# A change to a kernel

A Trainium2 kernel in raw Bass. Each change is traced through the code before it is run; then its result is given, and at the end why.

## The inputs

From the reference program:

~~~python
kernel_name = 'mk_seq_preln_d4_jaxref_r8_b746d8'
~~~

The reference program's inputs, by name, type and shape:

~~~text
L0_attn_x: float32 [8, 512, 128]
L0_attn_ln_gamma: float32 [128]
L0_attn_ln_beta: float32 [128]
L0_attn_w_qkv: float32 [128, 384]
L0_attn_b_qkv: float32 [384]
L0_attn_w_out: float32 [128, 128]
L0_attn_b_out: float32 [128]
L0_ffn_Wg: float32 [16, 128]
L0_ffn_bias_corr: float32 [16]
L0_ffn_W1: float32 [16, 64, 128]
L0_ffn_W2: float32 [16, 128, 64]
L0_ffn_Ws1: float32 [128, 128]
L0_ffn_Ws2: float32 [128, 128]
L1_attn_Wq: float32 [128, 128]
L1_attn_bq: float32 [128]
L1_attn_Wk: float32 [128, 128]
L1_attn_bk: float32 [128]
L1_attn_Wv: float32 [128, 128]
L1_attn_bv: float32 [128]
L1_attn_Wp: float32 [128, 128]
L1_attn_bp: float32 [128]
L1_ffn_Wqkv: float32 [384, 128]
L1_ffn_bqkv: float32 [384]
L1_ffn_Wo: float32 [128, 128]
L1_ffn_bo: float32 [128]
L1_ffn_g1: float32 [128]
L1_ffn_be1: float32 [128]
L1_ffn_g2: float32 [128]
L1_ffn_be2: float32 [128]
L1_ffn_Wg: float32 [8, 128]
L1_ffn_W1: float32 [8, 128, 512]
L1_ffn_b1: float32 [8, 512]
L1_ffn_W2: float32 [8, 512, 128]
L1_ffn_b2: float32 [8, 128]
L2_attn_W_in: float32 [128, 512]
L2_attn_conv_w: float32 [256, 4]
L2_attn_conv_b: float32 [256]
L2_attn_W_x: float32 [256, 33]
L2_attn_w_dt: float32 [256]
L2_attn_b_dt: float32 [256]
L2_attn_A_log: float32 [256, 16]
L2_attn_D: float32 [256]
L2_attn_W_out: float32 [256, 128]
L2_ffn_gate_w: float32 [8, 128]
L2_ffn_expert_bias: float32 [8]
L2_ffn_w_up: float32 [8, 512, 128]
L2_ffn_w_down: float32 [8, 128, 512]
L3_attn_Wq: float32 [128, 128]
L3_attn_bq: float32 [128]
L3_attn_Wk: float32 [128, 128]
L3_attn_bk: float32 [128]
L3_attn_Wv: float32 [128, 128]
L3_attn_bv: float32 [128]
L3_attn_Wo: float32 [128, 128]
L3_ffn_Wr: float32 [8, 128]
L3_ffn_A: float32 [8, 64, 128]
L3_ffn_Bw: float32 [8, 128, 64]
~~~

## The kernel

This version passes the check below. Parts that the changes do not touch are left out, as marked.

~~~python
from contextlib import ExitStack
import concourse.bass as bass
import numpy as np
from concourse import mybir
F32 = mybir.dt.float32
BF16, I32 = mybir.dt.bfloat16, mybir.dt.int32
ALU = mybir.AluOpType
ACT = mybir.ActivationFunctionType
AX = mybir.AxisListType
P = 128
B, T, C = 8, 512, 128
NT = T // P
H, HD = 16, 8
GH = 4
NG = H // GH
# ... lines 16 to 23 left out
DEEP = 12
# ... lines 25 to 34 left out
SB, SH, SD = 8, 4, 32
# ... lines 36 to 117 left out
def build(nc, x, pa, pb, pc, pd, pk, pkb, w1e, w2e, wa3, wb3, unused, out):
    top = ExitStack()
    with top:
# ... lines 121 to 136 left out
        back = [Tally(top.enter_context(nc.semaphore(f"back_{i}"))) for i in range(4)]
        memory = {}
        def buffers(ctx, tag, whole=True, words=ROOM):
            names = {"y": [P, NT, C], "h": [P, NT, C], "base": [P, NT, C], "hT": [P, T],
# ... lines 141 to 167 left out
        def run_lanes(lanes):
            with nc.Block() as block:
                @block.vector
                def _(dve):
                    take_turns(lanes("vector", dve))
                @block.gpsimd
                def _(gp):
                    take_turns(lanes("gpsimd", gp))
                @block.scalar
                def _(act):
                    take_turns(lanes("scalar", act))
                @block.sync
                def _(sp):
                    take_turns(lanes("sync", sp))
                @block.tensor
                def _(pe):
                    take_turns(lanes("tensor", pe))
# ... lines 185 to 231 left out
            dve.wait_ge(st.rstd, n)
            for j in range(NT):
                i = dve.tensor_scalar(dst[:, j, :], src[:, j, :], mom[:, j, 0:1], rstd[:, j:j + 1],
                                      ALU.subtract, ALU.mult)
            return i
        def norm_gpsimd(st, gp, t=0.0):
            st.norms["gpsimd"] += 1
            yield t + 1.0
            gp.wait_ge(st.moments, st.norms["gpsimd"])
            st.chain["gpsimd"](gp, gp.tensor_scalar(st.buf["veps"][:, :], st.buf["mom"][:, :, 1], EPS, None, ALU.add))
            gp.tensor_tensor(st.buf["rstd"][:, :], st.buf["veps"][:, :], mhalf[:, :], ALU.pow).then_inc(st.rstd, 1)
        def turn(pe, src, bank):
            for j in range(NT):
                i = pe.transpose(bank[:, j * P:(j + 1) * P], src[:, j, :], ident)
            return i
        def tiles(bank):
            return bank.rearrange("p (t c) -> p t c", t=NT)
        def rep(piece):
            return piece.unsqueeze(1).broadcast_to([P, NT, C])
        def attention_all(tag, xres, w, scale, causal=False, keep=None, corners=False, swapped=None, double=None, bo=None,
                          load=None, store=None, mixed=None, gated=None):
            wq, wk, wv, wo, bq, bk, bv = w
            with ExitStack() as ctx:
                def room(name, shape, dt=F32):
                    return sb(ctx, tag + name, shape, dt)
                Qs, Ks = room("Qs", [P, 4, H // 2, T], BF16), room("Ks", [P, 4, H // 2, T], BF16)
                vaug, prob = room("vaug", [P, 3, NT, H, 32]), room("prob", [P, DEEP, T])
                q32, r32 = room("q32", [P, 2, T]), room("r32", [P, 2, T])
                ro = room("ro", [P, 2, T]) if swapped else None
                parts, last_one = room("parts", [P, 3, 2, T], BF16), room("last_one", [P, 1])
                h, base = room("h", [P, NT, C]), room("base", [P, 3, NT, C])
                hT, hT2, oT, onorm = room("hT", [P, T]), room("hT2", [P, T]), room("oT", [P, T]), room("onorm", [P, NT, C])
                stats, mom, small = room("stats", [P, NT, 6]), room("mom", [P, NT, 2]), room("small", [P, 2, 4, NT])
                mixed_in = room("mixed_in", [P, 2, 4, NT, C]) if mixed else None
                stats2, mom2, small2 = room("stats2", [P, 2, NT, 6]), room("mom2", [P, 2, NT, 2]), room("small2", [P, 2, 2, NT])
                if gated:
                    wr, wup, wdown, out_view = gated
                    ly, lhT, lmid = room("ly", [P, NT, C]), room("lhT", [P, T]), room("lmid", [P, T])
                    lstats, lmom, lsmall = room("lstats", [P, NT, 6]), room("lmom", [P, NT, 2]), room("lsmall", [P, 4, NT])
                    lg, lcol, picks = room("lg", [P, 6, E8]), room("lcol", [P, 16]), room("picks", [P, 2, 4], I32)
                    up, down = room("up", [P, 2, P]), room("down", [P, 2, C])
                mx, negm, rden = room("mx", [P, 2, 16]), room("negm", [16, 2, P], BF16), room("rden", [P, 2, NT, GH, 2])
                select = prob[:, DEEP // 2:, :].rearrange("p a t -> p (a t)").bitcast(BF16).rearrange(
                    "p (n i h m) -> p n i h m", n=2, i=3, h=H // 2)
                flat = banks.rearrange("p a b t -> p (a b) t")
                raw = Qs[:, 2:4].rearrange("p b h t -> p (b h t)").bitcast(F32)[:, 0:width(PACK_KB)]
                M, Sc, V = flat[:, 0:4, :].rearrange("p (e k) t -> p e k t", e=2), flat[:, 4:7, :], flat[:, 7, :]
                used = {}
                def S(name):
                    if name not in used:
                        used[name] = pool[len(used)]
                    return used[name]
                links = {"vector": Chain(S("vector_chain")), "gpsimd": Chain(S("gpsimd_chain"))}
                first_query = [P * kt if causal else 0 for kt in range(NT)]
                keys = [P * (j + 1) if causal else T for j in range(NT)]
                NGB = B * NG
                lead_in = LEAD_IN + (4 if swapped else 0)
                def begin(b):
                    return 64.0 * b - lead_in
                early = begin(0) + (20.5 if mixed else 14.0)
                def max_at(g, c):
                    return 16.0 * g + 2 * c - DEPTH
                m_at = {("max", g, c): max_at(g, c) for g in range(NGB) for c in range(8)}
                m_at.update({("oturn", g): 32 * g + 38.2 for g in range(NGB // 2)})
                m_at.update({("v", b): begin(b) + 24.2 for b in range(B)})
                m_at.update({("out", b): 64 * b + 78.2 for b in range(B)})
                s_at = {("score", n): n - n % 2 + 0.3 + 0.01 * (n % 2) for n in range(64 * B)}
                s_at.update({("neg", g): max_at(g + 1, 0) + 0.6 for g in range(NGB)})
                places = [("place", pair, n) for pair in range(H // 2) for n in range(2)]
                s_at.update({u: 0.1 * i - 28.5 if i < 4 else 2.0 * (i - 4) - 26.6 for i, u in enumerate(places)})
                s_at.update({("turn", b): begin(b) + 12.7 for b in range(B)})
                names = ("q", "qs", "k", "ks") if swapped else ("q", "k")
                for n, name in enumerate(names):
                    s_at.update({(name, b): begin(b) + 16.7 + 2.0 * n for b in range(B)})
                s_at.update({("oback", b): 64 * b + 74.7 for b in range(B)})
                if gated:
                    s_at.update({("lturn", b): 64 * b + 112.7 for b in range(B)})
                    m_at.update({("logits", b): 64 * b + 119.3 for b in range(B)})
                    s_at.update({("mid", b): 64 * b + 141.7 for b in range(B)})
                    m_at.update({("lout", b): 64 * b + 149.2 for b in range(B)})
                m_place = {u: i for i, u in enumerate(sorted(m_at, key=lambda u: m_at[u]))}
                s_place = {u: i for i, u in enumerate(sorted(s_at, key=lambda u: s_at[u]))}
                assert len(set(m_at.values())) == len(m_at) and len(set(s_at.values())) == len(s_at)
                def m_bank(u):
                    return M[:, m_place[u] % 2]
                def s_bank(u):
                    return Sc[:, s_place[u] % 3, :]
                def m_free(pe, u):
                    if m_place[u] >= 2:
                        pe.wait_ge(S("m_read"), m_place[u] - 1)
                def s_free(pe, u):
                    if s_place[u] >= 3:
                        pe.wait_ge(S("s_read"), s_place[u] - 2)
                def m_wait(eng, u):
                    eng.wait_ge(S("m_written"), m_place[u] + 1)
                def s_wait(eng, u):
# ... lines 328 to 330 left out
                def s_done(eng, u):
                    eng.wait_ge(S("s_read"), s_place[u] + 1)
                def m_mark(u):
                    return m_at[u] + 1.0
                def s_mark(u):
                    return s_at[u] + 1.0
                def wait_grouped(eng, batches):
                    for n in range(4):
                        eng.wait_ge(S("grouped_%d" % n), 96 * (batches - 1))
                def value_halves(kt):
                    q0 = first_query[kt]
                    return [(q0, T)] if T - q0 <= 256 else [(q0, (q0 + T) // 2), ((q0 + T) // 2, T)]
                def tri_table(name, lo):
                    return kb(name)[lo:lo + HALF, :]
                def vector_maxima(dve):
                    for g in range(NGB):
                        for c in range(8):
                            u = ("max", g, c)
                            yield m_mark(u)
                            m_wait(dve, u)
# ... lines 351 to 363 stand in the diff
                    for g in range(NGB // 2):
                        b, own = divmod(g, NG // 2)
                        u = ("oturn", g)
                        yield m_mark(u)
                        m_wait(dve, u)
                        if own == 0 and b:
                            s_wait(dve, ("oback", b - 1))
                        o4 = m_bank(u)[:, 0, :].rearrange("p (t h w) -> p t h w", t=NT, h=GH)[:, :, :, 0:2 * (HD + 1)]
                        o4 = o4.rearrange("p t h (s w) -> p t h s w", s=2)
                        link(dve, dve.reciprocal(rden[:, g % 2], o4[:, :, :, :, HD]))
                        for n in range(2):
                            c0 = own * 64 + n * 32
                            i = dve.tensor_tensor(onorm[:, :, c0:c0 + 32].rearrange("p t (h d) -> p t h d", h=GH),
                                                  o4[:, :, :, n, 0:HD],
                                                  rden[:, g % 2, :, :, n].unsqueeze(3).broadcast_to([P, NT, GH, HD]), ALU.mult)
                        i.then_inc(S("m_read"), 1)
                def vector_first(dve):
                    link = links["vector"]
                    yield begin(0) + 1.0
                    link(dve, dve.memset(select.rearrange("p n i h m -> p (n i h m)").bitcast(F32), 0.0))
                    for n in range(2):
                        for term, own in enumerate(TERMS):
                            i = dve.tensor_copy(
                                select[:, n, own[n]].rearrange("p h (s c d) -> p h s c d", s=2, d=HD)[:, :, :, term, :],
# ... lines 388 to 395 left out
                    for n, (name, swap) in enumerate((("q", "qs"), ("k", "ks"))):
                        yield s_mark((swap if swapped else name, 0)) + 0.2
                        own, rest = q32[:, n, :], r32[:, n, :]
                        if swapped:
                            s_done(dve, (swap, 0))
# ... lines 401 to 409 left out
                        else:
                            s_done(dve, (name, 0))
# ... lines 412 to 415 left out
                def vector_batch(dve, b):
# ... lines 417 to 433 left out
                    if b >= 3:
                        dve.wait_ge(S("av_done"), 16 * (b - 2))
                    for n in range(4):
                        at, h0 = n % 2 * (HD + 1), GH * n
                        i = dve.tensor_tensor(
                            vaug[:, b % 3, :, h0:h0 + GH, at:at + HD],
                            tiles(m_bank(("v", b))[:, 0, :])[:, :, HD * h0:HD * (h0 + GH)].rearrange("p j (h d) -> p j h d", h=GH),
                            bv[:, HD * h0:HD * (h0 + GH)].rearrange("p (h d) -> p h d", h=GH).unsqueeze(1).broadcast_to(
# ... lines 442 to 446 left out
                    dve.tensor_tensor(xres[:, b, :, :], base[:, b % 3, :, :], tiles(m_bank(("out", b))[:, 0, :]),
                                      ALU.add).then_inc(S("m_read"), 1)
                def vector_gated(dve):
                    link = links["vector"]
                    for b in range(B):
# ... lines 452 to 469 left out
                        link(dve, dve.tensor_tensor(eq, logits, m1.broadcast_to([P, E8]), ALU.is_equal))
                        link(dve, dve.tensor_tensor(v, eq, kc("ramp8"), ALU.mult))
                        link(dve, dve.tensor_reduce(place[:, 0:1], v, AX.X, ALU.max))
                        link(dve, dve.tensor_tensor(eq, v, place[:, 0:1].broadcast_to([P, E8]), ALU.is_equal))
# ... lines 474 to 478 left out
                        link(dve, dve.tensor_tensor(eq, second, m2.broadcast_to([P, E8]), ALU.is_equal))
# ... lines 480 to 488 left out
                        if b:
                            s_done(dve, ("mid", b - 1))
# ... lines 491 to 512 left out
                def scalar_gated(act):
                    for b in range(B):
# ... lines 515 to 527 left out
                        act.activation(lhT[:, :], s_bank(("lturn", b)), ACT.Copy).then_inc(S("s_read"), 1)
# ... lines 529 to 538 left out
                        act.activation(lmid[:, :], s_bank(("mid", b)), ACT.Copy, scale=lcol[:, 12:13]).then_inc(S("s_read"), 1)
                def tensor_gated(pe):
                    for b in range(B):
                        yield s_at["lturn", b]
                        s_free(pe, ("lturn", b))
                        pe.wait_ge(S("l_normed"), b + 1)
                        turn(pe, ly, s_bank(("lturn", b))).then_inc(S("s_written"), 1)
                        yield m_at["logits", b]
                        m_free(pe, ("logits", b))
                        s_done(pe, ("lturn", b))
                        pe.matmul(m_bank(("logits", b))[:, 0, 0:E8], lhT[:, 0:1].broadcast_to([P, P]), wr,
                                  start=True, stop=True).then_inc(S("m_written"), 1)
                        yield s_at["mid", b]
                        s_free(pe, ("mid", b))
                        pe.wait_ge(S("l_loaded_%d" % (b % 2)), 64 * (b // 2 + 1))
                        pe.matmul(s_bank(("mid", b)), up[:, b % 2, :], lhT[:, :], start=True, stop=True).then_inc(S("s_written"), 1)
                        yield m_at["lout", b]
                        m_free(pe, ("lout", b))
                        s_done(pe, ("mid", b))
# ... lines 558 to 650 left out
                def gpsimd_set(gp):
# ... lines 652 to 654 left out
                    def values(n):
                        link(gp, gp.memset(vaug[:, n, :, :, :], 0.0))
                        ones = vaug[:, n].rearrange("p j (g s h) w -> p (j g) s h w", g=2, s=2)
# ... lines 658 to 676 left out
                def gpsimd_batch(gp, b):
# ... lines 678 to 703 left out
                    if swapped and b:
                        cos, sin = (swapped[n].unsqueeze(1).broadcast_to([P, 2, T]) for n in (4, 5))
                        yield t + 25.0
                        s_done(gp, ("ks", b))
# ... lines 708 to 710 left out
                    if b:
# ... lines 712 to 714 left out
                        else:
                            s_done(gp, ("k", b))
# ... lines 717 to 726 left out
                        gp.wait_ge(S("mid_ready"), b)
                        gp.tensor_tensor(parts[:, 2], r32[:, :, :], parts[:, 1], ALU.subtract).then_inc(S("low_ready"), 1)
                    yield t + 100.0
                    if b >= 3:
                        m_done(gp, ("out", b - 3))
                    own = base[:, b % 3]
                    if double:
                        for j in range(NT):
                            i = gp.tensor_scalar(own[:, j, :], x[:, j, :], nmean[:, j:j + 1], rstd[:, j:j + 1], ALU.add, ALU.mult)
                        link(gp, i)
                        link(gp, gp.tensor_tensor(own, own, x, ALU.add))
                        i = gp.tensor_tensor(own, own, rep(bo), ALU.add)
                    elif bo is not None:
                        i = gp.tensor_tensor(own, x, rep(bo), ALU.add)
                    else:
                        i = gp.tensor_copy(own, x)
                    i.then_inc(S("base_ready"), 1)
                def scalar_core(act):
                    for n in range(64 * B):
                        u, kt = ("score", n), n % 16 // GH
                        yield s_mark(u)
                        if n >= DEEP and n % 4 == 0:
                            act.wait_ge(S("av_done"), (n - DEEP) // 4 + 1)
                        s_wait(act, u)
                        act.activation(prob[:, n % DEEP, first_query[kt]:T], s_bank(u)[:, first_query[kt]:T],
                                       ACT.Exp, scale=scale).then_inc(S("s_read"), 1)
                def scalar_negs(act):
                    for g in range(NGB):
                        u = ("neg", g)
                        yield s_mark(u)
                        if g >= 2:
                            act.wait_ge(S("negmax_placed"), 32 * (g - 1))
                        s_wait(act, u)
                        act.activation(negm[:, g % 2, :], s_bank(u)[0:16, 0:P], ACT.Copy, scale=-1.0).then_inc(S("s_read"), 1)
                def scalar_places(act):
                    for u in places:
                        _, pair, n = u
                        yield s_mark(u)
                        s_wait(act, u)
                        if u == places[0]:
                            act.wait_ge(S("selected"), 2)
                        if n:
                            act.activation(Ks[:, 0, pair, :], s_bank(u), ACT.Identity, bias=last_one[:, 0:1]).then_inc(S("s_read"), 1)
                        else:
                            act.activation(Qs[:, 0, pair, :], s_bank(u), ACT.Copy).then_inc(S("s_read"), 1)
                def scalar_values(act):
                    for g in range(NGB // 2):
                        yield 32 * g + 36.0
                        act.wait_ge(S("av_done"), 8 * (g + 1))
                        if g:
                            m_wait(act, ("oturn", g - 1))
                        act.activation(oT[:, :], V, ACT.Copy).then_inc(S("av_taken"), 1)
                def scalar_batch(act, b):
                    yield s_mark(("turn", b))
                    s_wait(act, ("turn", b))
                    if b:
                        m_wait(act, ("v", b - 1))
                    if double:
                        act.activation(hT[:, :], s_bank(("turn", b)), ACT.Identity, bias=double[1],
                                       scale=double[0]).then_inc(S("s_read"), 1)
                    else:
                        act.activation(hT[:, :], s_bank(("turn", b)), ACT.Copy).then_inc(S("s_read"), 1)
                    targets = {"q": (q32, 0, bq), "k": (q32, 1, bk)}
                    if swapped:
                        targets.update(qs=(ro, 0, swapped[2]), ks=(ro, 1, swapped[3]))
                    for name in names:
                        to, n, bias = targets[name]
                        yield s_mark((name, b))
                        s_wait(act, (name, b))
                        if name == "q" and b == 1:
# ... lines 797 to 799 left out
                        if b == 0 and not swapped:
                            act.activation(parts[:, 0, n, :], s_bank((name, b)), ACT.Identity, bias=bias)
                        act.activation(to[:, n, :], s_bank((name, b)), ACT.Identity, bias=bias).then_inc(S("s_read"), 1)
                    yield s_mark(("oback", b))
                    s_wait(act, ("oback", b))
                    if b:
                        m_wait(act, ("out", b - 1))
                    act.activation(hT2[:, :], s_bank(("oback", b)), ACT.Copy).then_inc(S("s_read"), 1)
# ... lines 808 to 821 left out
                def sync_corners(sp):
                    for n in range(1, 4):
                        yield begin(n) + 36.0
                        sp.wait_ge(S("cleared"), 2 * n)
                        for lo in (0, HALF):
                            for stacked, name in ((Qs, "cornQ"), (Ks, "cornK")):
                                sp.dma_start(stacked[lo + KT:lo + KT + 2, n, :, :],
                                             kb(name, 2).unsqueeze(1).broadcast_to([2, H // 2, T])
# ... lines 830 to 835 left out
                         for k_side in (True, False) if own[k_side] == i]
                def sync_batch(sp, b):
                    t = begin(b)
                    yield t
                    for index, (i, term, k_side) in enumerate(sends):
                        if b == 0:
                            continue
                        yield t + ((42.0 + 2.2 * index) if swapped else (38.0 + 2.6 * index))
                        sp.wait_ge(S(("high_ready", "mid_ready", "low_ready")[i]), b)
                        if index < 2:
                            sp.wait_ge(S("cleared"), 2 * min(b, 3))
                            if b >= 2:
                                wait_grouped(sp, b)
                            if b >= 4:
                                s_wait(sp, ("score", 64 * (b - 3) - 1))
                        for par in range(2):
                            number = 2 * index + par
                            if number >= 4 or b >= 2:
                                sp.wait_ge(S("grouped_%d" % (number % 4)), 96 * (b - 1) + 16 * (number // 4))
                            send(sp, b, i, term, k_side, par, number)
                    if store is not None:
                        yield 64 * b + 82.0
                        m_done(sp, ("out", b))
                        sp.dma_start(store[:, b, :, :], xres[:, b, :, :]).then_inc(S("x_stored"), 16)
                        if b == B - 1:
                            sp.wait_ge(S("x_stored"), 16 * B)
                def sync_maxima(sp):
                    for g in range(NGB):
                        yield s_mark(("neg", g)) + 0.4
                        s_done(sp, ("neg", g))
                        if g:
                            sp.wait_ge(S("negmax_placed"), 32 * g)
                        own = 2 * (g % NG)
                        for par in range(2):
                            at_row = HALF * par + LAST
                            sp.dma_start(Qs[at_row:at_row + 1, g // NG % 4, own:own + 2, :],
                                         negm[8 * par:8 * par + 8, g % 2, :]).then_inc(S("negmax_placed"), 16)
                def tensor_maxima(pe):
                    for g in range(NGB):
                        b = g // NG
                        for c in range(8):
                            u, pair, j = ("max", g, c), 2 * (g % NG) + c // NT, c % NT
                            yield m_at[u]
                            if b == 0 and c == 0:
                                s_done(pe, ("place", pair + 1, 1))
# ... lines 881 to 886 left out
                            for par in range(2):
                                lo = HALF * par
                                i = pe.matmul(bank[:, par, 0:keys[j]], Qs[lo:lo + LAST, b % 4, pair, q:q + P],
                                              Ks[lo:lo + LAST, b % 4, pair, 0:keys[j]], start=True, stop=not causal)
                            if causal:
# ... lines 892 to 900 left out
                def tensor_negs(pe):
                    for g in range(NGB):
                        u = ("neg", g)
                        yield s_at[u]
                        s_free(pe, u)
                        m_done(pe, ("max", g, 7))
                        pe.transpose(s_bank(u)[0:16, 0:P], mx[:, g % 2, :], ident).then_inc(S("s_written"), 1)
                def tensor_places(pe):
                    for u in places:
                        _, pair, n = u
                        yield s_at[u]
# ... lines 912 to 915 left out
                        for i in range(3):
                            made = pe.matmul(s_bank(u), select[:, n, i, pair, :], parts[:, i, n, :],
                                             start=i == 0, stop=i == 2 and not corners)
                        if corners:
                            made = pe.matmul(s_bank(u), kb("cornL", 2), kb("cornK" if n else "cornQ", 2), start=False, stop=True)
                        made.then_inc(S("s_written"), 1)
                def tensor_scores(pe):
                    for n in range(0, 64 * B, 2):
                        g, r = divmod(n, 16)
                        b, kt = g // NG, r // GH
                        pair, q0 = 2 * (g % NG) + n % GH // 2, first_query[kt]
                        yield s_at["score", n]
                        if r == 0:
                            pe.wait_ge(S("negmax_placed"), 32 * (g + 1))
                        for par in range(2):
                            u, lo = ("score", n + par), HALF * par
                            s_free(pe, u)
                            pe.matmul(s_bank(u)[:, q0:T], Ks[lo:lo + HALF, b % 4, pair, kt * P:(kt + 1) * P],
                                      Qs[lo:lo + HALF, b % 4, pair, q0:T], start=True, stop=True).then_inc(S("s_written"), 1)
                def tensor_values(pe):
                    for a in range(16 * B):
                        g, kt = divmod(a, NT)
# ... lines 938 to 944 stand in the diff
                                else:
                                    s_done(pe, ("score", 4 * a + 3))
                                if kt == 0:
                                    if g % NG == 0:
                                        m_done(pe, ("v", b))
                                    if g % 2 == 0 and g:
                                        pe.wait_ge(S("av_taken"), g // 2)
                            for hl in range(GH):
                                i = pe.matmul(V[32 * hl:32 * hl + 32, q0:q1], vaug[:, b % 3, kt, g % NG * GH + hl, :],
                                              prob[:, (4 * a + hl) % DEEP, q0:q1], start=kt == 0 and half == 0 and g % 2 == 0,
                                              stop=kt == NT - 1 and g % 2 == 1,
                                              skip_group_check=True)
                            if half == len(spans) - 1:
                                i.then_inc(S("av_done"), 1)
                def tensor_turns(pe):
                    for g in range(NGB // 2):
                        u = ("oturn", g)
                        yield m_at[u]
                        m_free(pe, u)
                        pe.wait_ge(S("av_taken"), g + 1)
                        for j in range(NT):
                            i = pe.transpose(m_bank(u)[:, 0, j * P:(j + 1) * P], oT[:, j * P:(j + 1) * P], ident)
                        i.then_inc(S("m_written"), 1)
                def tensor_batch(pe, b):
                    yield s_at["turn", b]
                    s_free(pe, ("turn", b))
                    pe.wait_ge(S("h_ready"), b + 1)
                    turn(pe, h[:, :, :], s_bank(("turn", b))).then_inc(S("s_written"), 1)
                    weights = {"q": wq, "k": wk}
                    if swapped:
                        weights.update(qs=swapped[0], ks=swapped[1])
                    for name in names:
                        yield s_at[name, b]
                        s_free(pe, (name, b))
                        s_done(pe, ("turn", b))
                        pe.matmul(s_bank((name, b)), weights[name], hT[:, :], start=True, stop=True).then_inc(S("s_written"), 1)
                    yield m_at["v", b]
                    m_free(pe, ("v", b))
                    for j in range(NT):
                        i = pe.matmul(m_bank(("v", b))[:, 0, j * P:(j + 1) * P], hT[:, j * P:(j + 1) * P], wv, start=True, stop=True)
                    i.then_inc(S("m_written"), 1)
                    yield s_at["oback", b]
                    s_free(pe, ("oback", b))
                    m_done(pe, ("oturn", 2 * b + 1))
                    turn(pe, onorm[:, :, :], s_bank(("oback", b))).then_inc(S("s_written"), 1)
                    yield m_at["out", b]
                    m_free(pe, ("out", b))
                    s_done(pe, ("oback", b))
                    for j in range(NT):
                        i = pe.matmul(m_bank(("out", b))[:, 0, j * P:(j + 1) * P], hT2[:, j * P:(j + 1) * P], wo,
                                      start=True, stop=True)
                    i.then_inc(S("m_written"), 1)
                lanes = {"vector": [vector_first, vector_maxima, vector_values], "gpsimd": [gpsimd_set],
                         "scalar": [scalar_core, scalar_negs, scalar_places, scalar_values],
                         "sync": [sync_set, sync_maxima] + ([sync_corners] if corners else []),
                         "tensor": [tensor_maxima, tensor_negs, tensor_places, tensor_scores, tensor_values, tensor_turns]}
# ... lines 1001 to 1007 stand in the diff
                        lanes[name].append(lane)
                if gated:
                    for name, lane in (("vector", vector_gated), ("gpsimd", gpsimd_gated), ("scalar", scalar_gated),
                                       ("tensor", tensor_gated), ("sync", sync_gated)):
                        lanes[name].append(lane)
                def all_lanes(name, eng):
                    return [lane(eng) for lane in lanes[name]] + [batches[name](eng, b) for b in range(B)]
                run_lanes(all_lanes)
        def tri(n):
            full = kc("tri16").rearrange("p (a b) -> p a b", a=16)
            return full[:, 0:n, 0:n]
        def rank(st, dve, big, vals, n, ranks, t=NT):
            link = st.chain["vector"]
            shape = [P, t, n, n]
            other, own = vals.unsqueeze(2).broadcast_to(shape), vals.unsqueeze(3).broadcast_to(shape)
            gt, eq = (big[:, i, 0:t * n * n].rearrange("p (t a b) -> p t a b", t=t, a=n) for i in range(2))
            dve.tensor_tensor(gt, other, own, ALU.is_gt)
            link(dve, dve.tensor_tensor(eq, other, own, ALU.is_equal))
            link(dve, dve.tensor_tensor(eq, eq, tri(n).unsqueeze(1).broadcast_to(shape), ALU.mult))
# ... lines 1027 to 1053 left out
        def round_of(plans, offset=0.0):
            taken, programs = [0], []
            for s, plan in plans:
                st = Stream(s, pool, taken, memory[s])
                stages, entry = [], None
                for program, length, result in plan(st):
                    stages.append((program, length, entry))
                    entry = result
                programs.append(chain_of(stages, s * offset))
            run(programs)
        def moe0(st, wa, tag):
# ... lines 1065 to 1073 left out
            def vector(dve):
# ... lines 1075 to 1084 left out
                link(dve, dve.tensor_tensor(choice, sig, wa("bc0").unsqueeze(1).broadcast_to([P, NT, E0]), ALU.add))
# ... lines 1086 to 1101 left out
                link(dve, dve.tensor_tensor(masked.rearrange("p t (g r) -> p t g r", g=4),
                                            choice.rearrange("p t (g r) -> p t g r", g=4),
                                            gr.unsqueeze(3).broadcast_to([P, NT, 4, 4]), ALU.mult))
# ... lines 1105 to 1113 left out
                link(dve, dve.tensor_tensor(sc[:, 6], wsel, sc[:, 11, :, 0:1].broadcast_to([P, NT, E0]), ALU.mult))
# ... lines 1115 to 1189 left out
        with ExitStack() as ctx:
# ... lines 1191 to 1209 left out
            attention_all("a1_", xres, (wa("wq1"), wa("wk1"), wa("wv1"), wa("wp1"), c1[:, 0:1], c1[:, 1:2], wa("bv1")),
                          scale, causal=True, keep=wa("keep1"),
# ... lines 1212 to 1274 left out
        def units_all(x_view, hold_view, wb, run):
            with ExitStack() as ctx:
                def room(name, shape, dt=F32):
                    return sb(ctx, "u_" + name, shape, dt)
                xall, hold = room("xall", [P, B, NT, C]), room("hold", [P, B, NT, ROW])
                y, base, h = (room(n, [P, 2, NT, C]) for n in ("y", "base", "h"))
                hT, oT, h2T, qkT = room("hT", [P, 2, T]), room("oT", [P, 2, T]), room("h2T", [P, 2, T]), room("qkT", [P, 2, 2, T])
                v_sb, ones = room("v", [P, 2, NT, C]), room("ones", [P, SD])
                prob, pT = room("prob", [P, 2, SH, T]), room("pT", [P, 2, SH, T])
# ... lines 1284 to 1291 left out
                def S(name):
                    if name not in used:
                        used[name] = pool[len(used)]
                    return used[name]
# ... lines 1296 to 1329 left out
                def vector_set(dve):
                    yield 0.0
                    dve.tensor_copy(run, kc("region")).then_inc(S("counted"), 1)
                    dve.tensor_copy(hold.rearrange("p n j c -> p (n j) c")[:, :, C:ROW].bitcast(I32),
                                    wb("ids").bitcast(I32).unsqueeze(2)).then_inc(S("numbered"), 1)
# ... lines 1335 to 1371 left out
                def vector_post(dve, n):
# ... lines 1373 to 1387 left out
                    acc = base[:, r]
# ... lines 1389 to 1404 left out
                def vector_route(dve, n):
# ... lines 1406 to 1412 left out
                    read(dve.tensor_tensor(eq[:, :, :], logits, best[:, :].unsqueeze(2).broadcast_to(row), ALU.is_equal), "logits", n)
                    wait_read(dve, "logits", n)
                    link(dve, dve.tensor_tensor(eq[:, :, :], eq[:, :, :], kc("ramp8").unsqueeze(1).broadcast_to(row), ALU.mult))
                    link(dve, dve.tensor_reduce(first[:, :], eq[:, :, :], AX.X, ALU.max))
                    dve.tensor_tensor(mask[:, :, :], eq[:, :, :], first[:, :].unsqueeze(2).broadcast_to(row),
# ... lines 1418 to 1421 left out
                    link(dve, dve.tensor_tensor(pos[:, :, :], M_of("counts", n)[:, 0:NT * E8].rearrange("p (t e) -> p t e", t=NT),
                                                run.unsqueeze(1).broadcast_to(row), ALU.add))
# ... lines 1424 to 1436 left out
                def gpsimd_unit(gp, n):
# ... lines 1438 to 1443 left out
                    gp.tensor_tensor(base[:, r], y[:, r], rep(wb("bo")), ALU.add).then_inc(S("base_ready"), 1)
# ... lines 1445 to 1474 left out
                def scalar_exps(act, n):
                    t, r = begin(n), n % 2
                    for head in range(SH):
# ... lines 1478 to 1481 left out
                        for j in range(NT):
                            i = act.activation(prob[:, r, head, j * P:(j + 1) * P], Sc[:, head, j * P:(j + 1) * P], ACT.Exp,
# ... lines 1484 to 1523 left out
                def tensor_heads(pe, n):
                    t, r = begin(n), n % 2
                    for head in range(SH):
# ... lines 1527 to 1531 left out
                        for j in range(NT):
                            i = pe.transpose(Pt[:, m % 2, j * P:(j + 1) * P], prob[:, r, head, j * P:(j + 1) * P], ident)
# ... lines 1534 to 1590 left out
        def blocks_all(tag, blocks, func, w_rows, run, bias):
            columns = 2 * FF + (NF + C if bias else 0)
            with ExitStack() as ctx:
                def room(name, shape, dt=F32):
                    return sb(ctx, tag + name, shape, dt)
# ... lines 1596 to 1603 left out
                behind = [t.n for t in back]
                def S(name):
                    if name not in used:
                        used[name] = pool[len(used)]
                    return used[name]
# ... lines 1609 to 1611 left out
                def wait_back(eng, j):
                    eng.wait_ge(back[j % 4].sem, behind[j % 4] + 16 * (j // 4 + 1))
                def vector_starts(dve):
# ... lines 1615 to 1620 left out
                    link(dve, dve.tensor_tensor(over, n.unsqueeze(2).broadcast_to(wide_n),
                                                kc("k128").unsqueeze(1).broadcast_to(wide_n), ALU.is_gt))
                    link(dve, dve.tensor_reduce(nb, over, AX.X, ALU.add))
                    pairs = table[:, 0:E8 * E8].rearrange("p (e k) -> p e k", e=E8)
                    link(dve, dve.tensor_tensor(pairs, nb.unsqueeze(1).broadcast_to([P, E8, E8]), tri(E8), ALU.mult))
# ... lines 1626 to 1629 left out
                    link(dve, dve.tensor_tensor(past, cbi.unsqueeze(1).broadcast_to(wide_j),
                                                kc("jramp").unsqueeze(2).broadcast_to(wide_j), ALU.is_le))
# ... lines 1632 to 1635 left out
                    link(dve, dve.tensor_tensor(past, past, nb.unsqueeze(1).broadcast_to(wide_j), ALU.mult))
# ... lines 1637 to 1752 left out
        def mamba_all(xres, wc, wconv, acoef, views, later):
            STEP, LEAD = 4.0, 70.0
            POLY, SOFT = (53.5, 55.5, 56.8, 58.9), 60.2
            with ExitStack() as ctx:
                def room(name, shape, dt=F32):
                    return sb(ctx, "m_" + name, shape, dt)
# ... lines 1759 to 1773 left out
                def S(name):
                    if name not in used:
                        used[name] = pool[len(used)]
                    return used[name]
# ... lines 1778 to 1782 left out
                def vector_scan(dve):
                    def inputs(k):
# ... lines 1785 to 1790 left out
                        dve.tensor_tensor(u[:, k % 3], dtx[:, b % 2], R[:, k % 2, :].unsqueeze(1).broadcast_to([P, NCH, T]),
# ... lines 1792 to 1806 left out
                def vector_prepare(dve):
                    yield 0.0
                    taps = wc("convr").rearrange("p (k d) -> p k d", k=DC)
                    dve.tensor_tensor(taps, taps, wc("win")[:, 0:DI].unsqueeze(1).broadcast_to([P, DC, DI]),
# ... lines 1811 to 2040 left out
                def tensor_scan(pe):
                    def spread_b(k):
# ... lines 2043 to 2047 left out
                        pe.matmul(R[:, k % 2, :], kb("sel32", 96)[:, n:n + 1].broadcast_to([96, P]), G[:, b % 2, :],
                                  start=True, stop=True).then_inc(S("b_spread"), 1)
                    for k in range(DS * B):
# ... lines 2051 to 2057 left out
                        pe.matmul(R[:, (k + 1) % 2, :], kb("sel32", 96)[:, DS + n:DS + n + 1].broadcast_to([96, P]),
# ... lines 2059 to 2141 left out
        def route_all(xres, w, weights, run):
            with ExitStack() as ctx:
                def room(name, shape, dt=F32):
                    return sb(ctx, "r_" + name, shape, dt)
# ... lines 2146 to 2152 left out
                def S(name):
                    if name not in used:
                        used[name] = pool[len(used)]
                    return used[name]
# ... lines 2157 to 2160 left out
                def vector_set(dve):
                    yield 0.0
                    dve.tensor_copy(run, kc("region")).then_inc(S("counted"), 1)
                    dve.tensor_copy(ydat.rearrange("p k b j c -> p (k b j) c")[:, :, C:ROW].bitcast(I32),
                                    w("ids").bitcast(I32).unsqueeze(2)).then_inc(S("numbered"), 1)
                def vector_batch(dve, b):
# ... lines 2167 to 2185 left out
                    def wide(col):
                        return col.unsqueeze(2).broadcast_to(row)
                    ramp = kc("ramp8").unsqueeze(1).broadcast_to(row)
                    link(dve, dve.tensor_tensor(l, flat[:, 2 * r + 1, 0:NT * E8].rearrange("p (t e) -> p t e", t=NT),
                                                w("eb").unsqueeze(1).broadcast_to(row), ALU.add))
# ... lines 2191 to 2222 left out
                    link(dve, dve.tensor_tensor(pos, flat[:, 2 * r + 1, 64:64 + NT * E8].rearrange("p (t e) -> p t e", t=NT),
                                                run.unsqueeze(1).broadcast_to(row), ALU.add))
# ... lines 2225 to 2329 left out
def fixed_tables():
# ... lines 2331 to 2350 left out
    ramps = [np.broadcast_to(np.asarray(r, np.float32), (P, len(r))) for r in ramps]
# ... lines 2352 to 2361 left out
def kernel(**inputs):
# ... lines 2363 to 2365 left out
    def row(v):
        return np.broadcast_to(v.reshape(1, -1), (P, v.size))
# ... lines 2368 to 2373 left out
    order = np.arange(P).reshape(H, HD).T.reshape(-1)
    pairs = np.arange(P).reshape(H // 2, 2, HD).transpose(1, 2, 0).reshape(-1)
# ... lines 2376 to 2400 left out
    w1e = np.concatenate([a["L1_ffn_W1"], a["L1_ffn_W2"].reshape(E8, NF, P, C).transpose(0, 2, 1, 3).reshape(E8, P, FF),
                          a["L1_ffn_b1"].reshape(E8, NF, P).transpose(0, 2, 1),
                          np.broadcast_to(a["L1_ffn_b2"][:, None, :], (E8, P, C))], 2)
# ... lines 2404 to 2437 left out
~~~

## The check

Each version is built for the chip and then run in the instruction-level simulator with its race detector on. The run must end, and the outputs must be finite and agree with the reference within bounds. A version can fail by a data race, a semaphore race, a deadlock, NaN or inf, wrong values, a read of memory that it has not written, or a refusal by the build. The simulator fills memory that was never written with NaN and refuses most reads of bytes that still belong to an earlier tile. The race detector takes semaphore waits and drains, with what follows from them, as order. Queue order serves between TensorE's matmuls and transposes, except in the row-tile case below; on another engine it does not order a compute instruction's write after an earlier compute instruction's read, whatever the distance. It also counts as data races, when nothing orders them, two engines on one PSUM bank and 32-partition quadrant, reads included; two matmuls from different row tiles of one tiling mode into one bank and quadrant; and two Pool instructions in which different Q7 cores both read or both write the same 16 partitions, the cores being counted from each operand's start partition. A wait on an engine's compute instruction covers its earlier compute instructions. Most reads of SBUF or PSUM bytes last written under another tensor's name are refused, padding included.

## Change 1, to the kernel above

~~~diff
--- before.py
+++ after.py
@@ -351,13 +351,13 @@
                             both = mx[:, g % 2, :].rearrange("p (k c) -> p k c", k=2)
                             dve.tensor_reduce(both[:, :, c], m_bank(u)[:, :, 0:keys[c % NT]], AX.X,
                                               ALU.max).then_inc(S("m_read"), 1)
-                def vector_mask(dve):
+                def gpsimd_mask(gp):
                     for a in range(16 * B):
                         q0 = first_query[a % NT]
                         yield 4 * a + 5.2
-                        s_done(dve, ("score", 4 * a + 3))
+                        s_done(gp, ("score", 4 * a + 3))
                         own = prob[:, 4 * a % DEEP:4 * a % DEEP + 4, q0:q0 + P]
-                        dve.tensor_tensor(own, own, keep.unsqueeze(1).broadcast_to([P, 4, P]),
+                        gp.tensor_tensor(own, own, keep.unsqueeze(1).broadcast_to([P, 4, P]),
                                          ALU.min).then_inc(S("p_masked"), 1)
                 def vector_values(dve):
                     link = links["vector"]
@@ -938,7 +938,7 @@
                         b = g // NG
                         spans = value_halves(kt)
                         for half, (q0, q1) in enumerate(spans):
-                            yield 4 * a + (7.6 if causal else 6.5) + half * (0.05 if kt == NT - 1 else 2.0)
+                            yield 4 * a + (9.6 if causal else 6.5) + half * (0.05 if kt == NT - 1 else 2.0)
                             if half == 0:
                                 if causal:
                                     pe.wait_ge(S("p_masked"), a + 1)
@@ -1001,7 +1001,7 @@
                 batches = {"vector": vector_batch, "gpsimd": gpsimd_batch, "scalar": scalar_batch,
                            "sync": sync_batch, "tensor": tensor_batch}
                 if causal:
-                    lanes["vector"].append(vector_mask)
+                    lanes["gpsimd"].append(gpsimd_mask)
                 if mixed:
                     for name, lane in (("vector", vector_mixed), ("gpsimd", gpsimd_mixed), ("scalar", scalar_mixed),
                                        ("sync", sync_mixed)):
~~~

### Trace

1. The hunks, in order.
   - Hunk 1: `vector_mask` becomes `gpsimd_mask`. It has the same mark `4 * a + 5.2`, the same wait on score `4 * a + 3`, the same in-place `min` on four `prob` slots and the same increment of `p_masked`.
   - Hunk 2: for causal attention, the PE mark of value step `a` moves from `4 * a + 7.6` to `4 * a + 9.6`.
   - Hunk 3: the lane joins the gpsimd list instead of the vector list.

2. Are the operands legal on Pool? `prob` is `[P, DEEP, T]` F32 made by `room`, so it is in SBUF. `own` is `[128, 4, 128]`, and `keep.unsqueeze(1).broadcast_to([P, 4, P])` matches it. `keep` comes from `wa("keep1")`, a packed table like the weights. No PSUM operand appears. All operands start at partition 0, so core k keeps partitions 16k to 16k+15 throughout.

3. Does Pool see finished exps? For a=0 it waits for `s_read` at `s_place[("score", 3)] + 1`. ScalarE makes that increment on its exp, and the wait covers the earlier exps of slots 0 to 3. For a=1 the slots are 4 to 7, for a=2 they are 8 to 11, and a=3 returns to 0 to 3. For a=127, 508 % 12 = 4, so the slots are 4 to 7.

4. Is slot reuse ordered? Exp n=12 waits for `av_done` 1. Value step 0 increments it after waiting for `p_masked` 1, which Pool gives on completing mask 0. The chain Pool, PE, ScalarE, Pool orders mask 0 before exp 12 and before mask 3. Exp 508 waits for (508-12)/4+1 = 125, so value 124 and mask 124 are finished.

5. Are `select` (slots 6 to 11) and `keep` safe for Pool? PE reads `select` in the place matmuls. ScalarE's place copies wait for those matmuls and increment the same `s_read` count before score 7, so mask 1 inherits that order. For `keep`, Pool's wait leads through the exp and the score matmul to matmuls that used `wq1` from the same `wa` pack. The load's own wait is left out.

6. `p_masked` has one incrementer, Pool, in queue order, and PE waits for `a + 1`. The removed vector lane took only its score wait with it. Could a vector instruction have relied on it? The printed vector waits name their own producers, for example `m_wait` before maxima and before `oturn`, and `av_done` before `vaug` for b>=3. The partly hidden vector lines cannot be checked.

7. Can Pool's new waits block its older work? Mask a has mark 4a+5.2 and needs an exp marked about 4a+3.3, which is earlier. Printed Pool work such as `base` at `t + 100.0` feeds later marks. Mask 0 waits for score 3, whose inputs come from batch 0 preparation at negative marks.

8. Does PE's later mark starve ScalarE? Exp 4m waits for value m-3. Its second half is at 4(m-3)+11.6 = 4m-0.4, and the matmul of score 4m is at 4m+0.3. For m=3 that is 11.6 against 12.3, so PE reaches the value first.

9. `scalar_values` is tighter. At 32g+36.0 it waits for `av_done` 8(g+1), given by value 8g+7. That value has a single span because T-q0 = 128, and its new mark is 32g+37.6. It was 35.6, so ScalarE now blocks on a PE item with a later mark. Does PE need blocked ScalarE work to get there?

10. For g=0, PE issues scores 36 and 37 at 36.3 and 36.31 before 37.6. Each needs the unit three places back, which is score 33 and 34, or a unit between. Those exps are marked at most 35.31, before 36.0, so they are issued. Score 38 is at 38.3, after the value. A cycle needs a fourth S unit in (35.0, 37.6). `oback` is at 74.7 modulo 32 = 10.7, outside. `neg` could add one at most, since negs are 16 apart. `turn`, `q` and `k` hang on the left-out `LEAD_IN`. The place matmuls at -28.5 follow `k` at 18.7 or more minus the lead, so the lead exceeds 47.2. Both `q` and `k` would have to fall in the window along with the scores, which a lead near 50 does not give. The last trip, g=3 of a batch, repeats this modulo 32.

11. Later consumers hold: `oturn` at 32g+38.2 follows 37.6 and waits for `av_taken`. Value 8g+8 at 32g+41.6 waits for the same count, so V is not overwritten early.

12. Weighing: no race or illegal operand is found. The riskiest point is the ScalarE wait at 36.0 against the PE mark 37.6; three S banks with only scores 36 and 37 in between close it, subject to the unseen constants. The riskiest new access, Pool's in-place write, is closed by `pe.wait_ge(S("p_masked"), a + 1)` and the `av_done` wait. The forecast is a pass, with deadlock as the main remaining risk.

Verdict before the run: it passes the check (chance of passing: 77 in 100).

### Result

The version was refused by the build.

~~~text
AssertionError: tensor_tensor on nc.gpsimd: min with in0 dt.float32, in1 dt.float32 and out dt.float32 has no Pool-engine datapath: with a floating-point out the Pool engine runs only pow, or add, subtract and mult on floating-point inputs (neuron-cc: NCC_IBIR766 "the Pool engine only supports pow/add/subtract/mult for float TensorTensor", or NCC_IXCG966 / NCC_IXCG083 when in0 is a 32- or 64-bit integer); use nc.vector.tensor_tensor
  line 173, in run_lanes: @block.gpsimd
  line 175, in _: take_turns(lanes("gpsimd", gp))
  line 112, in take_turns: mark = next(first[2], None)
  line 360, in gpsimd_mask: gp.tensor_tensor(own, own, keep.unsqueeze(1).broadcast_to([P, 4, P]),
~~~

## Trying a fix

The build refuses `gp.tensor_tensor` in `gpsimd_mask`, printed line 360. With in0, in1 and out all float32, `min` has no Pool datapath; a floating-point result allows only pow, add, subtract and mult. Hunk 1 moved the two-tensor `ALU.min` from VectorE unchanged. Step 2 checked memory, shapes and partitions, but not the operation. Other printed Pool `tensor_tensor` calls use pow, add or subtract.

The repair must zero masked entries on Pool, even if an exp is infinite, since infinity times zero is NaN. Taking `keep`'s masked entries as likely 0 and the others at least 1, a minimum with 1.0 makes it a 0/1 mask. A scalar minimum bounds `own`, then `mult` masks it. `links["gpsimd"]` orders these dependent writes and reads. Changing `keep` in place needs no new room.

~~~diff
--- before.py
+++ after.py
@@ -353,11 +353,15 @@
                                               ALU.max).then_inc(S("m_read"), 1)
                 def gpsimd_mask(gp):
+                    link = links["gpsimd"]
                     for a in range(16 * B):
                         q0 = first_query[a % NT]
                         yield 4 * a + 5.2
                         s_done(gp, ("score", 4 * a + 3))
+                        if a == 0:
+                            link(gp, gp.tensor_scalar(keep, keep, 1.0, None, ALU.min))
                         own = prob[:, 4 * a % DEEP:4 * a % DEEP + 4, q0:q0 + P]
+                        link(gp, gp.tensor_scalar(own, own, 1e30, None, ALU.min))
                         gp.tensor_tensor(own, own, keep.unsqueeze(1).broadcast_to([P, 4, P]),
-                                         ALU.min).then_inc(S("p_masked"), 1)
+                                         ALU.mult).then_inc(S("p_masked"), 1)
                 def vector_values(dve):
                     link = links["vector"]
~~~

The two-tensor operation is now `mult`, which the message allows, and each operand is finite, so masked entries become zero. The main risks are a refusal of `min` in Pool's `tensor_scalar`, a left-out reader or unexpected values of `keep`, and the ScalarE wait at 36.0 against the PE mark 37.6. `p_masked` still rises once per step, after the last write. A pass is more likely than not. Chance of passing: 72 in 100.

The patched version deadlocked.

~~~text
DeadlockException: Deadlock detected!
simulate(): machine quiescent with 22 timeline(s) still parked — deadlock:
  core 0 I-10487: parked on SemWait { wait: SyncWait { sync_type: semaphore, id: 115, ant_name: Some("signal_14"), wait_mode: sem_ge_imm, wait_value: Some(8), wait_reg: None }, receive_overhead_ns: 8 }
  core 0 I-10489: parked on DeviceAcquire { device: Engine { engine: Activation, component: WAIT_STAGE }, role: OTHER, parts: DeviceParts { mask: 65535, mode: 0 } }
  core 0 I-11855: parked on SemWait { wait: SyncWait { sync_type: semaphore, id: 107, ant_name: Some("signal_6"), wait_mode: sem_ge_imm, wait_value: Some(69), wait_reg: None }, receive_overhead_ns: 0 }
  core 0 I-12928: parked on SemWait { wait: SyncWait { sync_type: semaphore, id: 107, ant_name: Some("signal_6"), wait_mode: sem_ge_imm, wait_value: Some(67), wait_reg: None }, receive_overhead_ns: 12 }
[cut]
~~~

### A second try, on top of the first

The first refusal is gone: the masked kernel now builds and runs. That fault had hidden a wait cycle from hunk 2, which steps 9 and 10 wrongly dismissed.

The list is cut. An Activation timeline is held behind I-10487, which wants `signal_14` at 8. This is likely `scalar_values` for g=0, asking `av_done` for 8 at mark 36.0. The eighth value step, a=7, moved from 35.6 to 37.6 on TensorE. I-12928 wants `signal_6` at 67, likely TensorE's `s_free` for place 69, and I-11855 wants 69. ScalarE waits for a=7, while TensorE first needs an S bank that ScalarE would read next.

For causal attention, `scalar_values` must follow 37.6 and precede `oturn` at 38.2: 37.9 does both.

~~~diff
--- before.py
+++ after.py
@@ -776,5 +776,5 @@
                 def scalar_values(act):
                     for g in range(NGB // 2):
-                        yield 32 * g + 36.0
+                        yield 32 * g + (37.9 if causal else 36.0)
                         act.wait_ge(S("av_done"), 8 * (g + 1))
                         if g:
~~~

ScalarE reads S units with TensorE marks below 36.9 before it waits at 37.9. TensorE could stall ahead of a=7 only with four S units between 36.9 and 37.6, where no score lies. `oturn` at 38.2 and the next V write at 41.6 still follow. The other attention calls keep 36.0. The risks are another cycle through left-out lanes, or wrong values from the changed `keep`, which the deadlock may have hidden. Chance of passing: 77 in 100.

The patched version passed the check.

The run confirms the masked arithmetic and the wait order with 37.9; the patched version was not run on a chip. The patch cures both faults for the check and keeps the mask on Pool, at the price of a second Pool instruction per step, one more on `keep`, and a later place for the `oT` copy in ScalarE's issue order. That `keep` holds 0 or at least 1, and who owns `signal_14` and `signal_6`, were guesses at left-out lines. "steps 9 and 10 wrongly dismissed": step 9 only asked; step 10 dismissed. "must follow 37.6 and precede `oturn` at 38.2" is too strict: a mark between the two keeps the order of the chain, but neither mark is a hard bound. That no other cycle is left rests on the run, since some lanes and constants are left out.

## Why change 1 failed

The rule that decides the build comes from its message: on Pool, a float `tensor_tensor` has only a short list of operations, and `min` is not among them. Before the change the call was issued through `dve`, which accepts it. `take_turns` meets the refusal while it advances the lane, so no schedule or semaphore value enters into it.

The second run showed another fault. Marks fix the order in which each engine's lanes are issued, and a wait blocks everything behind it on that engine. A wait whose mark precedes its producer's is safe only if the producer's engine can reach the producer without anything that stands behind that wait, directly or through another engine. Before the change, value step 8g+7 stood at 32g+35.6, ahead of the `scalar_values` wait at 32g+36.0. Hunk 2 reversed that order, and the run with the later ScalarE mark agrees with this reading.

On a chip. The build refuses this version, so no program exists and nothing reaches a chip.

The trace in hindsight. Step 2 asked "Are the operands legal on Pool?" and answered with memory space, shape and start partition, never asking whether Pool has `min` for float32 `tensor_tensor`. Hunk 1 prints `ALU.min` on the unchanged last line of the call, and `room`, which makes `prob`, prints `dt=F32`. The printed Pool arithmetic gives only a hint: it uses add, subtract, mult and pow, while `max` and comparisons appear on `dve`.

Step 12's "no race or illegal operand is found" inherited that gap. Its main remaining risk, deadlock, did follow once the operation was replaced. Its statement that three S banks "with only scores 36 and 37 in between close it" repeats the error of step 10.

Step 9 compared 36.0 with 37.6 rightly and asked the right question. Step 10 answered it wrongly. After granting that `neg` could add one unit, it asked for both `q` and `k`, though one more would make four units with scores 36 and 37. It also left out `qs` and `ks`, which `names` adds when `swapped` is set, and it went from "the lead exceeds 47.2", which is only a lower bound, to "a lead near 50". Which units met there rests on left-out constants, so the reversed marks called for a repair rather than a dismissal.

Step 10 also miscounts: "g=3 of a batch" does not exist. `scalar_values` runs g over `NGB // 2` = 16, two per batch, so the last is 15. The patched version puts the wait at 32g+37.9, after the value's mark.

To carry over. When an elementwise instruction moves from the Vector engine to Pool, check the ALU operation together with the input and output dtypes against what Pool accepts, besides memory space and shape. A float32 `tensor_tensor` with `min` is refused there, while `tensor_scalar` with `min` was built. When a producer's mark moves later, look at each wait on it that now has the earlier mark: it may stay only if the producer can be reached without anything issued behind that wait. Otherwise a mark has to move, as one of the two did here, or the dependence between them has to go.
